# Linear attention with output projection, residual and batch normalisation

A Trainium2 kernel in raw Bass, and a series of changes to it. Each change is traced through the code, then its result is given.

The kernel works on eight pairs of images, and `run_slots` gives each compute engine its own order of stages over the pairs, with lags of up to six slots. ScalarE rounds `x_sb` into `x_hi`, and VectorE (pair 0) or GpSimd (pairs 1 to 7) writes the remainder into `x_lo`, so that TensorE can project keys and values with three matmuls per 128-column chunk into the two halves of `kv_ps`. VectorE, ScalarE and GpSimd turn the keys into a softmax over each head; TensorE then forms the context, multiplies it by both outer weights, adds the identity for the residual, and applies the resulting matrix to `x_hi` and `x_lo`. VectorE gathers batch statistics per pair, and after the last pair VectorE and ScalarE write the scaled and shifted result into `y_sb` for the stores. Counting semaphores with monotone thresholds order the engines, and each load of `x` has its own `x_landed` semaphore.

## The reference

~~~python
import numpy as np
import jax
import jax.numpy as jnp
def _softmax(x, axis=-1):
    return jax.nn.softmax(x, axis=axis)
def _gelu(x):
    return jax.nn.gelu(x, approximate=True)
def _silu(x):
    return jax.nn.silu(x)
def _sigmoid(x):
    return jax.nn.sigmoid(x)
def _layernorm(x, axis=-1, eps=1e-05):
    m = jnp.mean(x, axis=axis, keepdims=True)
    v = jnp.var(x, axis=axis, keepdims=True)
    return (x - m) / jnp.sqrt(v + eps)
def _scatter_add(tgt, idx, src, axis=0):
    return tgt.at[idx].add(src)
def _segment_sum(src, seg, n):
    return jax.ops.segment_sum(src, seg, n)
kernel_name = 'mk_conv_seq_d1_conv_nchw512_r4_563306'
def setup_inputs(seed: int=0):
    np.random.seed(seed)
    _w = jnp.asarray
    def _rec_inputs():
        import jax
        import jax.numpy as jnp
        _gk = jax.random.key(seed)
        x = -0.000125 + 0.9999 * jax.random.normal(jax.random.fold_in(_gk, 1), (16, 128, 16, 16), jnp.float32)
        return x
    x = _rec_inputs()
    def _L0_conv_setup():
        import jax, jax.numpy as jnp
        import numpy as np
        B, C, H, W, HEADS = (16, 128, 16, 16, 8)
        EPS = 1e-05
        key = jax.random.key(seed)
        ks = jax.random.split(key, 5)
        s = C ** (-0.5)
        return {'x': jax.random.normal(ks[0], (B, C, H, W), dtype=jnp.float32), 'Wq': jax.random.normal(ks[1], (C, C), dtype=jnp.float32) * s, 'Wk': jax.random.normal(ks[2], (C, C), dtype=jnp.float32) * s, 'Wv': jax.random.normal(ks[3], (C, C), dtype=jnp.float32) * s, 'Wo': jax.random.normal(ks[4], (C, C), dtype=jnp.float32) * s, 'gamma': jnp.ones((C,), dtype=jnp.float32), 'beta': jnp.zeros((C,), dtype=jnp.float32)}
    _L0_conv_all = _L0_conv_setup()
    _L0_conv_in = {k: v for k, v in _L0_conv_all.items() if k in ('Wq', 'Wk', 'Wv', 'Wo', 'gamma', 'beta')}
    del _L0_conv_all
    return {'x': x, 'L0_conv_Wq': _L0_conv_in['Wq'], 'L0_conv_Wk': _L0_conv_in['Wk'], 'L0_conv_Wv': _L0_conv_in['Wv'], 'L0_conv_Wo': _L0_conv_in['Wo'], 'L0_conv_gamma': _L0_conv_in['gamma'], 'L0_conv_beta': _L0_conv_in['beta']}
def reference(x, L0_conv_Wq, L0_conv_Wk, L0_conv_Wv, L0_conv_Wo, L0_conv_gamma, L0_conv_beta):
    import jax
    import jax.numpy as jnp
    def _L0_conv_ref(x, Wq, Wk, Wv, Wo, gamma, beta):
        import jax, jax.numpy as jnp
        import numpy as np
        B, C, H, W, HEADS = (16, 128, 16, 16, 8)
        EPS = 1e-05
        Bb, Cc, Hh, Ww = x.shape
        d = Cc // HEADS
        n = Hh * Ww
        def proj(Wt):
            return jnp.einsum('oc,bchw->bohw', Wt, x).reshape(Bb, HEADS, d, n)
        q = proj(Wq)
        k = proj(Wk)
        v = proj(Wv)
        k = jax.nn.softmax(k, axis=-2)
        context = jnp.einsum('bhdn,bhen->bhde', k, v)
        out = jnp.einsum('bhdn,bhde->bhen', q, context)
        out = out.reshape(Bb, Cc, Hh, Ww)
        out = jnp.einsum('oc,bchw->bohw', Wo, out)
        y = out + x
        mean = jnp.mean(y, axis=(0, 2, 3), keepdims=True)
        var = jnp.var(y, axis=(0, 2, 3), keepdims=True)
        yn = (y - mean) * jax.lax.rsqrt(var + EPS)
        return yn * gamma[None, :, None, None] + beta[None, :, None, None]
    def _gn(v, G=32, eps=1e-05):
        B_, C_, H_, W_ = v.shape
        g = v.reshape(B_, G, C_ // G, H_, W_)
        m = jnp.mean(g, axis=(2, 3, 4), keepdims=True)
        s = jnp.var(g, axis=(2, 3, 4), keepdims=True)
        return ((g - m) / jnp.sqrt(s + eps)).reshape(v.shape)
    def _ln_c(v, eps=1e-06):
        m = jnp.mean(v, axis=1, keepdims=True)
        s = jnp.var(v, axis=1, keepdims=True)
        return (v - m) / jnp.sqrt(s + eps)
    def _ln_t(v, eps=1e-05):
        m = jnp.mean(v, axis=-1, keepdims=True)
        s = jnp.var(v, axis=-1, keepdims=True)
        return (v - m) / jnp.sqrt(s + eps)
    def _to_tokens(v):
        B_, C_, H_, W_ = v.shape
        return v.reshape(B_, C_, H_ * W_).transpose(0, 2, 1)
    def _from_tokens(t, like):
        B_, C_, H_, W_ = like.shape
        return t.transpose(0, 2, 1).reshape(B_, C_, H_, W_)
    x = _L0_conv_ref(x, L0_conv_Wq, L0_conv_Wk, L0_conv_Wv, L0_conv_Wo, L0_conv_gamma, L0_conv_beta)
    return x
_drawn_inputs = setup_inputs
def setup_inputs(seed=0):
    import zlib
    import numpy as np
    out = dict(_drawn_inputs(seed))
    spreads = {'L0_conv_gamma': (1.0, 0.2), 'L0_conv_beta': (0.0, 0.1)}
    factors = {}
    for name, (base, spread) in spreads.items():
        noise = np.random.default_rng([zlib.crc32(name.encode()), seed]).standard_normal(out[name].shape)
        drawn = base * np.exp(spread * noise) if base else spread * noise
        out[name] = jnp.asarray(drawn.astype(out[name].dtype))
    for name, factor in factors.items():
        out[name] = (out[name] * factor).astype(out[name].dtype)
    return out
~~~

## The kernel

This version passes the check below.

~~~python
from contextlib import ExitStack
import concourse.bass as bass
from concourse import mybir
ALU = mybir.AluOpType
ACT = mybir.ActivationFunctionType
AX = mybir.AxisListType
F32 = mybir.dt.float32
F32R = mybir.dt.float32r
BF16 = mybir.dt.bfloat16
B = 16
C = 128
N = 256
HEADS = 8
D = C // HEADS
CH = N // 128
PAIRS = B // 2
PN = 2 * N
EPS = 1e-5
def attention_batchnorm(nc: bass.Bass, x, w, affine, out):
    with ExitStack() as ctx:
        def sb(name, shape, dt=F32):
            return ctx.enter_context(nc.sbuf_tensor(name, shape, dt))
        def ps(name, shape, dt=F32):
            return ctx.enter_context(nc.psum_tensor(name, shape, dt))
        def sem(name):
            return ctx.enter_context(nc.semaphore(name))
        w_sb = sb("w_sb", [C, 4 * C])
        wkv = w_sb[:, 0:2 * C]
        wq = w_sb[:, 2 * C:3 * C]
        woT = w_sb[:, 3 * C:4 * C]
        wkv_hi = sb("wkv_hi", [C, 2 * C], F32R)
        wkv_lo = sb("wkv_lo", [C, 2 * C], F32R)
        head_mask = sb("head_mask", [C, C])
        identity = sb("identity", [C, 2, C], BF16)
        gamma_beta = sb("gamma_beta", [C, 2])
        x_sb = sb("x_sb", [C, PAIRS, PN])
        y_sb = sb("y_sb", [C, PAIRS, PN])
        x_hi = sb("x_hi", [C, PAIRS, PN], F32R)
        x_lo = sb("x_lo", [C, PAIRS, PN], F32R)
        k_max = sb("k_max", [128, PAIRS, 2 * CH * HEADS])
        probs = sb("probs", [128, PAIRS, 2 * CH, C])
        k_sum = sb("k_sum", [128, PAIRS, 2 * CH * HEADS])
        k_inv = sb("k_inv", [128, PAIRS, 2 * CH * HEADS])
        v_sb = sb("v_sb", [128, PAIRS, 2 * CH, C])
        ct_sb = sb("ct_sb", [C, PAIRS, 2, C])
        u_sb = sb("u_sb", [C, PAIRS, 2 * C])
        a_hi = sb("a_hi", [C, PAIRS, 2 * C], F32R)
        a_lo = sb("a_lo", [C, PAIRS, 2 * C], F32R)
        warm = sb("warm", [C, 512], BF16)
        stats = sb("stats", [C, PAIRS * 6])
        mean_var = sb("mean_var", [C, 2])
        eps = sb("eps", [C, 1])
        std = sb("std", [C, 1])
        rstd = sb("rstd", [C, 1])
        scale = sb("scale", [C, 1])
        shift = sb("shift", [C, 1])
        kv_ps = ps("kv_ps", [128, 2, 2 * CH, 2 * C])
        ct_ps = ps("ct_ps", [C, 512])
        u_ps = ps("u_ps", [C, 512])
        a_ps = ps("a_ps", [C, 512])
        y_ps = ps("y_ps", [C, PN])
        wkv_landed = sem("wkv_landed")
        wqo_landed = sem("wqo_landed")
        warm_set = sem("warm_set")
        eps_set = sem("eps_set")
        affine_landed = sem("affine_landed")
        x_landed = [sem(f"x_landed{i}") for i in range(5)]
        mask_zeroed = sem("mask_zeroed")
        consts_ready = sem("consts_ready")
        w_hi_ready = sem("w_hi_ready")
        w_lo_ready = sem("w_lo_ready")
        x_hi_ready = sem("x_hi_ready")
        x_lo_ready = sem("x_lo_ready")
        first_lo_ready = sem("first_lo_ready")
        kv_ready = sem("kv_ready")
        max_ready = sem("max_ready")
        shift_ready = sem("shift_ready")
        exp_ready = sem("exp_ready")
        sum_ready = sem("sum_ready")
        inv_ready = sem("inv_ready")
        probs_ready = sem("probs_ready")
        v_ready = sem("v_ready")
        ct_ready = sem("ct_ready")
        ct_masked = sem("ct_masked")
        u_ready = sem("u_ready")
        u_copied = sem("u_copied")
        a_ready = sem("a_ready")
        a_hi_ready = sem("a_hi_ready")
        a_lo_ready = sem("a_lo_ready")
        y_ready = sem("y_ready")
        y_copied = sem("y_copied")
        y_counted = sem("y_counted")
        aggregated = sem("aggregated")
        rstd_ready = sem("rstd_ready")
        scale_ready = sem("scale_ready")
        shift_final = sem("shift_final")
        std_ready = sem("std_ready")
        out_by_vector = sem("out_by_vector")
        out_by_scalar = sem("out_by_scalar")
        stored = sem("stored")
        PIECES = [(0, 1), (1, 2), (2, 4), (4, 8), (8, 16)]
        x_view = x_sb[:, :, :].rearrange("c p (b n) -> c (p b) n", n=N)
        y_view = y_sb[:, :, :].rearrange("c p (b n) -> c (p b) n", n=N)
        y_all = y_sb[:, :, :].rearrange("c p n -> c (p n)")
        BY_VECTOR = [(0, N), (N, PN), (PN, 2 * PN), (3 * PN, 4 * PN), (4 * PN, 5 * PN), (5 * PN, 6 * PN)]
        BY_SCALAR = [2, 7, 6]
        STORES = [(0, 1, 1, 0), (1, 4, 3, 0), (4, 6, 0, 1), (6, 8, 4, 0), (8, 12, 6, 0), (12, 16, 0, 3)]
        LAG_C, LAG_A, LAG_Y = 3, 4, 5
        WARM_UP = 10
        AHEAD = 2
        POOL_AHEAD = 2
        def run_slots(*stages):
            for t in range(-2, PAIRS + 6):
                for stage, lag in stages:
                    if 0 <= t - lag < PAIRS:
                        stage(t - lag)
        block = ctx.enter_context(nc.Block())
        @block.sync
        def _(sp):
            sp.dma_start(w_sb[:, 0:2 * C], w[:, 0:2 * C]).then_inc(wkv_landed, 16)
            for i, (lo, hi) in enumerate(PIECES):
                sp.dma_start(x_view[:, lo:hi, :], x[lo:hi].rearrange("b c n -> c b n")).then_inc(x_landed[i], 16)
                if i == 2:
                    sp.dma_start(w_sb[:, 2 * C:4 * C], w[:, 2 * C:4 * C]).then_inc(wqo_landed, 16)
            sp.dma_start(gamma_beta[:, :], affine).then_inc(affine_landed, 16)
            for lo, hi, vector_steps, scalar_steps in STORES:
                if vector_steps:
                    sp.wait_ge(out_by_vector, vector_steps)
                if scalar_steps:
                    sp.wait_ge(out_by_scalar, scalar_steps)
                sp.dma_start(out[lo:hi].rearrange("b c n -> c b n"), y_view[:, lo:hi, :]).then_inc(stored, 16)
            sp.wait_ge(stored, 16 * len(STORES))
        @block.gpsimd
        def _(pool):
            nc.gpsimd.memset(head_mask[:, :], 1.0).then_inc(mask_zeroed, 1)
            nc.gpsimd.memset(identity[:, :, :], 0.0).then_inc(mask_zeroed, 1)
            pool.wait_ge(mask_zeroed, 2)
            blocks = head_mask[:, :].rearrange("p (h d) -> p h d", d=D)
            nc.gpsimd.affine_select(out=blocks, in_=blocks, compare_op=ALU.is_ge, fill=0.0, base=0,
                                    pattern=[[-D, HEADS], [0, D]], channel_multiplier=1).then_inc(mask_zeroed, 1)
            pool.wait_ge(mask_zeroed, 3)
            nc.gpsimd.affine_select(out=blocks, in_=blocks, compare_op=ALU.is_ge, fill=0.0, base=D - 1,
                                    pattern=[[D, HEADS], [0, D]], channel_multiplier=-1).then_inc(consts_ready, 1)
            nc.gpsimd.affine_select(out=identity[:, :, :], in_=identity[:, :, :], compare_op=ALU.not_equal,
                                    fill=1.0, base=0, pattern=[[0, 2], [-1, C]],
                                    channel_multiplier=1).then_inc(consts_ready, 1)
            def split_lo(p):
                pool.wait_ge(x_hi_ready, 2 * p + 2)
                nc.gpsimd.tensor_tensor(x_lo[:, p, :], x_sb[:, p, :], x_hi[:, p, :].bitcast(F32),
                                        ALU.subtract).then_inc(x_lo_ready, 1)
            def normalise(p):
                pool.wait_ge(inv_ready, p + 1)
                inv = k_inv[:, p, :].rearrange("n (g o) -> n g o", o=1).to_broadcast([128, 2 * CH * HEADS, D])
                heads = probs[:, p].rearrange("n g (h d) -> n (g h) d", d=D)
                nc.gpsimd.tensor_tensor(heads, heads, inv, ALU.mult).then_inc(probs_ready, 1)
            for p in range(1, POOL_AHEAD):
                split_lo(p)
            run_slots((normalise, 0), (lambda p: split_lo(p) if p >= POOL_AHEAD else None, -AHEAD))
        @block.scalar
        def _(act):
            def split_hi(p):
                for i, (lo, hi) in enumerate(PIECES):
                    if lo == 2 * p:
                        act.wait_ge(x_landed[i], 16)
                nc.scalar.activation(x_hi[:, p, :], x_sb[:, p, :], ACT.Copy).then_inc(x_hi_ready, 2)
            for image in range(2):
                act.wait_ge(x_landed[image], 16)
                px = slice(image * N, (image + 1) * N)
                nc.scalar.activation(x_hi[:, 0, px], x_sb[:, 0, px], ACT.Copy).then_inc(x_hi_ready, 1)
            for p in range(1, AHEAD):
                split_hi(p)
            def exponentials(p):
                act.wait_ge(shift_ready, p + 1)
                nc.scalar.activation(probs[:, p], probs[:, p], ACT.Exp).then_inc(exp_ready, 1)
            def copy_values(p):
                nc.scalar.activation(v_sb[:, p], kv_ps[:, p % 2, :, C:2 * C], ACT.Copy).then_inc(v_ready, 1)
            def copy_u(p):
                act.wait_ge(u_ready, p + 1)
                nc.scalar.activation(u_sb[:, p, :], u_ps[:, 0:2 * C], ACT.Copy).then_inc(u_copied, 1)
            def split_a_hi(p):
                act.wait_ge(a_ready, p + 1)
                nc.scalar.activation(a_hi[:, p, :], a_ps[:, 0:2 * C], ACT.Copy).then_inc(a_hi_ready, 1)
            def copy_y(p):
                act.wait_ge(y_ready, p + 1)
                nc.scalar.activation(y_sb[:, p, :], y_ps[:, :], ACT.Copy).then_inc(y_copied, 1)
            def copy_y_but_last(p):
                if p < PAIRS - 1:
                    copy_y(p)
            run_slots((split_a_hi, LAG_A), (copy_u, LAG_C), (exponentials, 0), (copy_y_but_last, LAG_Y), (copy_values, 0),
                      (lambda p: split_hi(p) if p >= AHEAD else None, -AHEAD))
            act.wait_ge(aggregated, 1)
            nc.scalar.activation(std[:, :], mean_var[:, 1:2], ACT.Sqrt, bias=eps[:, 0:1]).then_inc(std_ready, 1)
            act.wait_ge(shift_final, 1)
            for p in BY_SCALAR:
                nc.scalar.activation(y_sb[:, p, :], y_sb[:, p, :] if p < PAIRS - 1 else y_ps[:, :], ACT.Identity,
                                     bias=shift[:, 0:1], scale=scale[:, 0:1]).then_inc(out_by_scalar, 1)
        @block.vector
        def _(dve):
            nc.vector.memset(warm[:, :], 0.0).then_inc(warm_set, 1)
            nc.vector.memset(eps[:, :], EPS).then_inc(eps_set, 1)
            dve.wait_ge(wkv_landed, 16)
            nc.vector.tensor_copy(wkv_hi[:, :], wkv).then_inc(w_hi_ready, 1)
            dve.wait_ge(w_hi_ready, 1)
            nc.vector.tensor_tensor(wkv_lo[:, :], wkv, wkv_hi[:, :].bitcast(F32), ALU.subtract).then_inc(w_lo_ready, 1)
            for image in range(2):
                dve.wait_ge(x_hi_ready, image + 1)
                px = slice(image * N, (image + 1) * N)
                nc.vector.tensor_tensor(x_lo[:, 0, px], x_sb[:, 0, px], x_hi[:, 0, px].bitcast(F32),
                                        ALU.subtract).then_inc(first_lo_ready, 1)
            def keys(p):
                return kv_ps[:, p % 2, :, 0:C].rearrange("n g (h d) -> n g h d", d=D)
            def largest_keys(p):
                dve.wait_ge(kv_ready, p + 1)
                nc.vector.tensor_reduce(k_max[:, p, :], keys(p), AX.X, ALU.max).then_inc(max_ready, 1)
            def shift_keys(p):
                dve.wait_ge(max_ready, p + 1)
                largest = k_max[:, p, :].rearrange("n (g h o) -> n g h o", g=2 * CH, o=1)
                nc.vector.tensor_tensor(probs[:, p].rearrange("n g (h d) -> n g h d", d=D), keys(p),
                                        largest.to_broadcast([128, 2 * CH, HEADS, D]),
                                        ALU.subtract).then_inc(shift_ready, 1)
            def sum_heads(p):
                dve.wait_ge(exp_ready, p + 1)
                nc.vector.tensor_reduce(k_sum[:, p, :], probs[:, p].rearrange("n g (h d) -> n (g h) d", d=D),
                                        AX.X, ALU.add).then_inc(sum_ready, 1)
            def invert_sums(p):
                dve.wait_ge(sum_ready, p + 1)
                nc.vector.reciprocal(k_inv[:, p, :], k_sum[:, p, :]).then_inc(inv_ready, 1)
            def mask_context(p):
                dve.wait_ge(ct_ready, p + 1)
                if p == 0:
                    dve.wait_ge(consts_ready, 2)
                nc.vector.tensor_tensor(ct_sb[:, p], ct_ps[:, 0:2 * C].rearrange("e (b d) -> e b d", b=2),
                                        head_mask[:, :].rearrange("e (o d) -> e o d", o=1).to_broadcast([C, 2, C]),
                                        ALU.mult).then_inc(ct_masked, 1)
            def split_a_lo(p):
                dve.wait_ge(a_hi_ready, p + 1)
                nc.vector.tensor_tensor(a_lo[:, p, :], a_ps[:, 0:2 * C], a_hi[:, p, :].bitcast(F32),
                                        ALU.subtract).then_inc(a_lo_ready, 1)
            def count_y(p):
                if p < PAIRS - 1:
                    dve.wait_ge(y_copied, p + 1)
                else:
                    dve.wait_ge(y_ready, p + 1)
                nc.vector.bn_stats(stats[:, p * 6:(p + 1) * 6], y_sb[:, p, :] if p < PAIRS - 1 else y_ps[:, :]
                                   ).then_inc(y_counted, 1)
            run_slots((largest_keys, 0), (mask_context, LAG_C), (shift_keys, 0), (split_a_lo, LAG_A), (count_y, LAG_Y + 1),
                      (sum_heads, 0), (invert_sums, 0))
            dve.wait_ge(y_counted, PAIRS)
            nc.vector.bn_aggr(mean_var[:, :], stats[:, :]).then_inc(aggregated, 1)
            dve.wait_ge(std_ready, 1)
            nc.vector.reciprocal(rstd[:, :], std[:, :]).then_inc(rstd_ready, 1)
            dve.wait_ge(rstd_ready, 1)
            dve.wait_ge(affine_landed, 16)
            nc.vector.tensor_tensor(scale[:, :], rstd[:, :], gamma_beta[:, 0:1], ALU.mult).then_inc(scale_ready, 1)
            dve.wait_ge(scale_ready, 1)
            nc.vector.scalar_tensor_tensor(out=shift[:, :], in0=mean_var[:, 0:1], scalar=scale[:, 0:1],
                                           in1=gamma_beta[:, 1:2], op0=ALU.mult, op1=ALU.subtract,
                                           reverse1=True).then_inc(shift_final, 1)
            dve.wait_ge(shift_final, 1)
            dve.wait_ge(y_copied, PAIRS - 1)
            for lo, hi in BY_VECTOR:
                seg = y_all[:, lo:hi]
                nc.vector.tensor_scalar(seg, seg, scale[:, 0:1], shift[:, 0:1], ALU.mult,
                                        ALU.add).then_inc(out_by_vector, 1)
        @block.tensor
        def _(pe):
            def project(p, image):
                pe.wait_ge(x_hi_ready, 2 * p + image + 1)
                if image == 0:
                    if p >= 2:
                        pe.wait_ge(v_ready, p - 1)
                    if p == 0:
                        pe.wait_ge(w_lo_ready, 1)
                if p == 0:
                    pe.wait_ge(first_lo_ready, image + 1)
                elif image == 0:
                    pe.wait_ge(x_lo_ready, p)
                for g in range(CH * image, CH * image + CH):
                    px = slice(g * 128, (g + 1) * 128)
                    kv = kv_ps[:, p % 2, g, :]
                    nc.tensor.matmul(kv, x_hi[:, p, px], wkv_hi[:, :], start=True, stop=False)
                    nc.tensor.matmul(kv, x_hi[:, p, px], wkv_lo[:, :], start=False, stop=False)
                    last = nc.tensor.matmul(kv, x_lo[:, p, px], wkv_hi[:, :], start=False, stop=True)
                if image == 1:
                    last.then_inc(kv_ready, 1)
            def context(p):
                pe.wait_ge(probs_ready, p + 1)
                pe.wait_ge(v_ready, p + 1)
                if p >= 1:
                    pe.wait_ge(ct_masked, p)
                for image in range(2):
                    for g in range(CH):
                        last = nc.tensor.matmul(ct_ps[:, image * C:(image + 1) * C], v_sb[:, p, image * CH + g, :],
                                                probs[:, p, image * CH + g, :], start=(g == 0), stop=(g == CH - 1))
                last.then_inc(ct_ready, 1)
            def times_wo(p):
                if p == 0:
                    pe.wait_ge(wqo_landed, 16)
                pe.wait_ge(ct_masked, p + 1)
                if p >= 1:
                    pe.wait_ge(u_copied, p)
                for image in range(2):
                    last = nc.tensor.matmul(u_ps[:, image * C:(image + 1) * C], ct_sb[:, p, image, :], woT,
                                            start=True, stop=True)
                last.then_inc(u_ready, 1)
            def times_wq(p):
                if p >= 1:
                    pe.wait_ge(a_lo_ready, p)
                if p == 0:
                    pe.wait_ge(consts_ready, 2)
                nc.tensor.matmul(a_ps[:, 0:2 * C], identity[:, 0, :], identity[:, :, :].rearrange("c b o -> c (b o)"),
                                 start=True, stop=False)
                pe.wait_ge(u_copied, p + 1)
                nc.tensor.matmul(a_ps[:, 0:2 * C], wq, u_sb[:, p, :], start=False, stop=True).then_inc(a_ready, 1)
            def apply(p):
                pe.wait_ge(a_hi_ready, p + 1)
                if p >= 1:
                    pe.wait_ge(y_copied, p)
                pe.wait_ge(a_lo_ready, p + 1)
                for image in range(2):
                    y = y_ps[:, image * N:(image + 1) * N]
                    cols, px = slice(image * C, (image + 1) * C), slice(image * N, (image + 1) * N)
                    nc.tensor.matmul(y, a_hi[:, p, cols], x_hi[:, p, px], start=True, stop=False)
                    nc.tensor.matmul(y, a_hi[:, p, cols], x_lo[:, p, px], start=False, stop=False)
                    last = nc.tensor.matmul(y, a_lo[:, p, cols], x_hi[:, p, px], start=False, stop=True)
                last.then_inc(y_ready, 1)
            pe.wait_ge(warm_set, 1)
            for _ in range(WARM_UP):
                nc.tensor.matmul(y_ps[:, :], warm[:, 0:C], warm[:, :], start=True, stop=True)
            run_slots((lambda p: project(p, 0), 0), (lambda p: project(p, 1), 0), (context, LAG_C), (times_wq, LAG_A),
                      (times_wo, LAG_C), (apply, LAG_Y))
def kernel(x, L0_conv_Wq, L0_conv_Wk, L0_conv_Wv, L0_conv_Wo, L0_conv_gamma, L0_conv_beta):
    import numpy as np
    import concourse.bacc as bacc
    from concourse.bass_utils import run_bass_kernel_spmd
    x = np.asarray(x)
    shape = x.shape
    arrays = {
        "x_dram": np.ascontiguousarray(x).reshape(B, C, N),
        "w_dram": np.concatenate([np.asarray(L0_conv_Wk).T, np.asarray(L0_conv_Wv).T,
                                  np.asarray(L0_conv_Wq), np.asarray(L0_conv_Wo).T], axis=1),
        "affine_dram": np.stack([np.asarray(L0_conv_gamma), np.asarray(L0_conv_beta)], axis=1),
    }
    nc = bacc.Bacc("TRN2", target_bir_lowering=False, num_devices=1)
    args = [nc.dram_tensor(n, a.shape, mybir.dt.from_np(a.dtype), kind="ExternalInput").ap()
            for n, a in arrays.items()]
    args.append(nc.dram_tensor("out_dram", (B, C, N), F32, kind="ExternalOutput").ap())
    attention_batchnorm(nc, *args)
    result = run_bass_kernel_spmd(nc, [arrays], core_ids=[0])
    return result.results[0]["out_dram"].reshape(shape)
~~~

## The check

Each version is built for the chip and then run in the instruction-level simulator with its race detector on. The run must end, and the outputs must be finite and agree with the reference within bounds. A version can fail by a data race (a PSUM bank conflict among them), a semaphore race, a deadlock, NaN or inf, wrong values, a read of memory that it has not written, or a refusal by the build. The simulator fills memory that was never written with NaN and refuses most reads of bytes that still belong to an earlier tile.

## Change 1, to the kernel above

~~~diff
--- before.py
+++ after.py
@@ -64,7 +64,7 @@
         warm_set = sem("warm_set")
         eps_set = sem("eps_set")
         affine_landed = sem("affine_landed")
-        x_landed = [sem(f"x_landed{i}") for i in range(5)]
+        x_landed = [sem(f"x_landed{i}") for i in range(6)]
         mask_zeroed = sem("mask_zeroed")
         consts_ready = sem("consts_ready")
         w_hi_ready = sem("w_hi_ready")
@@ -98,7 +98,7 @@
         out_by_vector = sem("out_by_vector")
         out_by_scalar = sem("out_by_scalar")
         stored = sem("stored")
-        PIECES = [(0, 1), (1, 2), (2, 4), (4, 8), (8, 16)]
+        PIECES = [(0, 1), (1, 2), (2, 4), (4, 6), (6, 8), (8, 16)]
         x_view = x_sb[:, :, :].rearrange("c p (b n) -> c (p b) n", n=N)
         y_view = y_sb[:, :, :].rearrange("c p (b n) -> c (p b) n", n=N)
         y_all = y_sb[:, :, :].rearrange("c p n -> c (p n)")
~~~

The change splits the load of images 4 to 7 into two loads of two images each, and lengthens `x_landed` to six semaphores. Two things are to be checked: whether `split_hi(p)` waits, itself or through an earlier call, for every entry of `PIECES` that carries images of pair p, and whether the `i == 2` branch still issues the `wqo_landed` load exactly once.

For pair 0, ScalarE waits on `x_landed[0]` and `x_landed[1]`, the loads of images 0 and 1. After that `split_hi(p)` waits on entry i where `lo == 2 * p`: pair 1 finds (2, 4) at i = 2, pair 2 finds (4, 6) at 3, pair 3 finds (6, 8) at 4, pair 4 finds (8, 16) at 5. Pairs 5, 6 and 7 match nothing, but their images 10 to 15 lie in (8, 16), and ScalarE's stream has already passed that wait in `split_hi(4)`. Indices 0 to 5 fit the six semaphores, and each is raised to 16 by one load. GpSimd and VectorE read `x_sb` only behind `x_hi_ready`, which these copies raise. Every reader is covered.

The loop's i takes the value 2 once, at (2, 4), so one load adds 16 to `wqo_landed`. `times_wo(0)` waits for that 16 in slot 3, and `times_wq(0)` stands in slot 4 of the same stream. Both weight halves are present when read.

Verdict: it passes the check.

Result: the version passed the check.

## Change 2, to the kernel above

~~~diff
--- before.py
+++ after.py
@@ -71,7 +71,6 @@
         w_lo_ready = sem("w_lo_ready")
         x_hi_ready = sem("x_hi_ready")
         x_lo_ready = sem("x_lo_ready")
-        first_lo_ready = sem("first_lo_ready")
         kv_ready = sem("kv_ready")
         max_ready = sem("max_ready")
         shift_ready = sem("shift_ready")
@@ -147,7 +146,7 @@
             def split_lo(p):
                 pool.wait_ge(x_hi_ready, 2 * p + 2)
                 nc.gpsimd.tensor_tensor(x_lo[:, p, :], x_sb[:, p, :], x_hi[:, p, :].bitcast(F32),
-                                        ALU.subtract).then_inc(x_lo_ready, 1)
+                                        ALU.subtract).then_inc(x_lo_ready, 2)
             def normalise(p):
                 pool.wait_ge(inv_ready, p + 1)
                 inv = k_inv[:, p, :].rearrange("n (g o) -> n g o", o=1).to_broadcast([128, 2 * CH * HEADS, D])
@@ -206,7 +205,7 @@
                 dve.wait_ge(x_hi_ready, image + 1)
                 px = slice(image * N, (image + 1) * N)
                 nc.vector.tensor_tensor(x_lo[:, 0, px], x_sb[:, 0, px], x_hi[:, 0, px].bitcast(F32),
-                                        ALU.subtract).then_inc(first_lo_ready, 1)
+                                        ALU.subtract).then_inc(x_lo_ready, 1)
             def keys(p):
                 return kv_ps[:, p % 2, :, 0:C].rearrange("n g (h d) -> n g h d", d=D)
             def largest_keys(p):
@@ -271,10 +270,7 @@
                         pe.wait_ge(v_ready, p - 1)
                     if p == 0:
                         pe.wait_ge(w_lo_ready, 1)
-                if p == 0:
-                    pe.wait_ge(first_lo_ready, image + 1)
-                elif image == 0:
-                    pe.wait_ge(x_lo_ready, p)
+                pe.wait_ge(x_lo_ready, 2 * p + image + 1)
                 for g in range(CH * image, CH * image + CH):
                     px = slice(g * 128, (g + 1) * 128)
                     kv = kv_ps[:, p % 2, g, :]
~~~

The change removes `first_lo_ready` and has VectorE's two half-pair subtractions and GpSimd's `split_lo` all count on `x_lo_ready`, by 1 and 2. Two things are to be checked: whether `2 * p + image + 1` is reachable for every pair and image, and whether reaching it implies that the part of `x_lo` which `project(p, image)` reads is written, whichever engine increments first.

VectorE adds 1 twice for pair 0, and GpSimd adds 2 for each of pairs 1 to 7, so `x_lo_ready` ends at 2 + 14 = 16. The largest threshold is 2 * 7 + 1 + 1 = 16, so every wait can be met. For p ≥ 1, everything short of `split_lo(p)` sums to at most 2 + 2 * (p - 1) = 2p, below the 2p + 1 that `project(p, 0)` asks for, so those pairs are guarded.

Pair 0 is not. `project(0, 0)` waits for 1, meant to be VectorE's first half subtraction. `split_lo(1)` waits only for `x_hi_ready` at 4, which ScalarE reaches with `split_hi(1)`; ScalarE's waits there are on `x_landed`, and none follows VectorE or TensorE. So GpSimd's update is not ordered after TensorE's wait, and it can take the semaphore from 0 to 2 by itself.

TensorE's other waits there, `x_hi_ready` and `w_lo_ready`, both come before VectorE's subtraction. The wait for 1 can therefore be met by either engine, and through GpSimd's update `x_lo[:, 0, px]` may still be unwritten: a race on `x_lo_ready`. The wait for 2 in `project(0, 1)` is exposed likewise.

Verdict: it fails with a semaphore race.

Result: the version failed with a semaphore race.

~~~text
SemaphoreRace: Pool (I-85) increments semaphore 115:x_lo_ready from 2 to 4 and is not ordered after PE (I-364)'s wait for it >= 1, which can be met by DVE (I-215) (incremented it to 1) and also by this update: on hardware the wait may pass after either.
~~~

## Change 3, to the kernel above

This one passes the check and is taken as given; later changes start from it.

~~~diff
--- before.py
+++ after.py
@@ -145,7 +145,7 @@
                                     fill=1.0, base=0, pattern=[[0, 2], [-1, C]],
                                     channel_multiplier=1).then_inc(consts_ready, 1)
             def split_lo(p):
-                pool.wait_ge(x_hi_ready, 2 * p + 2)
+                pool.wait_ge(x_hi_ready, 2 * (p + 1))
                 nc.gpsimd.tensor_tensor(x_lo[:, p, :], x_sb[:, p, :], x_hi[:, p, :].bitcast(F32),
                                         ALU.subtract).then_inc(x_lo_ready, 1)
             def normalise(p):
~~~

## Change 4, on top of change 3

~~~diff
--- before.py
+++ after.py
@@ -120,7 +120,7 @@
             sp.dma_start(w_sb[:, 0:2 * C], w[:, 0:2 * C]).then_inc(wkv_landed, 16)
             for i, (lo, hi) in enumerate(PIECES):
                 sp.dma_start(x_view[:, lo:hi, :], x[lo:hi].rearrange("b c n -> c b n")).then_inc(x_landed[i], 16)
-                if i == 2:
+                if i == 3:
                     sp.dma_start(w_sb[:, 2 * C:4 * C], w[:, 2 * C:4 * C]).then_inc(wqo_landed, 16)
             sp.dma_start(gamma_beta[:, :], affine).then_inc(affine_landed, 16)
             for lo, hi, vector_steps, scalar_steps in STORES:
~~~

The change issues the load of `w_sb[:, 2 * C:4 * C]` after the fourth entry of `PIECES` instead of the third. Two things are to be checked: whether the `i == 3` branch runs exactly once so that `wqo_landed` reaches 16, and whether every matmul that reads `wq` or `woT` comes after the wait on `wqo_landed` in `times_wo(0)`.

`PIECES` has five entries, so i runs from 0 to 4 and equals 3 once, at (4, 8). One load of `w_sb[:, 2 * C:4 * C]` is issued there with `.then_inc(wqo_landed, 16)`. SP waits on nothing before the stores, so this load goes out whatever the other engines do, and `wqo_landed` reaches 16. The Trainium skill (DMA: Bandwidth & Descriptors) states that the full 16 means all the data has landed. The `x` pieces keep their own semaphores and entries, so the later position of this load moves no threshold.

The columns loaded are `wq` and `woT`. `woT` is read only in `times_wo`, where pair 0 runs `pe.wait_ge(wqo_landed, 16)` before its matmuls. `wq` is read only in `times_wq`; its first call falls in slot 4 (`LAG_A`), while `times_wo(0)` falls in slot 3 (`LAG_C`) of the same TensorE stream. `times_wq(0)` also waits for `u_copied` at 1, which follows `u_ready` from `times_wo(0)`. VectorE's weight split reads only columns 0 to 2C behind `wkv_landed`. Every reader comes after the landing.

Verdict: it passes the check.

Result: the version passed the check.
